# A change to a kernel

A Trainium2 kernel in raw Bass. Each change is traced through the code before it is run; then its result is given, and at the end why.

## The inputs

The reference program's inputs, by name, type and shape:

~~~text
x: float32 [128, 64, 128]
ctx_1024: float32 [128, 64, 128]
mask_BxS2_if1: int32 [128, 64]
mask_Bx1xSxS2_ik1: int32 [128, 1, 64, 64]
g_xattn: float32 [2]
g_ffn: float32 [2]
L0_xattn_Wq: float32 [128, 128]
L0_xattn_bq: float32 [128]
L0_xattn_Wk: float32 [128, 128]
L0_xattn_bk: float32 [128]
L0_xattn_Wv: float32 [128, 128]
L0_xattn_bv: float32 [128]
L0_xattn_Wo: float32 [128, 128]
L0_xattn_bo: float32 [128]
L0_ffn_gate_w: float32 [64, 128]
L0_ffn_gate_bias: float32 [64]
L0_ffn_eg_w: float32 [64, 64, 128]
L0_ffn_eu_w: float32 [64, 64, 128]
L0_ffn_ed_w: float32 [64, 128, 64]
L0_ffn_sg_w: float32 [128, 128]
L0_ffn_su_w: float32 [128, 128]
L0_ffn_sd_w: float32 [128, 128]
L1_xattn_Wq: float32 [128, 128]
L1_xattn_Wk: float32 [128, 128]
L1_xattn_Wv: float32 [128, 128]
L1_xattn_Wo: float32 [128, 128]
L1_xattn_bo: float32 [128]
L1_ffn_gate_w: float32 [8, 128]
L1_ffn_gate_up_proj: float32 [8, 1024, 128]
L1_ffn_down_proj: float32 [8, 128, 512]
~~~

## The kernel

This version passes the check below. Parts that the changes do not touch are left out, as marked.

~~~python
from contextlib import ExitStack
import numpy as np
import concourse.bass as bass
from concourse import mybir
F32 = mybir.dt.float32
F32R = mybir.dt.float32r
BF16 = mybir.dt.bfloat16
I32 = mybir.dt.int32
ACT = mybir.ActivationFunctionType
ALU = mybir.AluOpType
AX = mybir.AxisListType
P = 128
B, S, H = 128, 64, 128
HEADS, HD = 16, 8
HP = HEADS // 2
PAIRS = B * S // P
TILES = B * S // 512
NT = 4
# ... lines 19 to 34 left out
def need(eng, sem, value):
    if isinstance(value, int) and value <= 0:
        return
    eng.wait_ge(sem, value)
# ... lines 39 to 41 left out
    def n(self, k=0):
        return self.i * 2 + (self.off + k)
    def times(self, m, k=0, plus=0):
        return self.i * (2 * m) + (m * (self.off + k) + plus)
# ... lines 46 to 49 left out
    def has(self, k=0):
        return not isinstance(self.i, int) or 0 <= self.n(k) < self.count
# ... lines 52 to 59 left out
def build(nc, A, rotary, out):
# ... lines 61 to 66 left out
    with stack:
        def sb(name, shape, dt=F32):
            return stack.enter_context(nc.sbuf_tensor(name, shape, dt))
        def sem(name):
            return stack.enter_context(nc.semaphore(name))
        x_res = sb("x_res", [P, PAIRS, H])
        stats = sb("stats", [P, PAIRS, 6])
        mean = sb("mean", [P, PAIRS])
        rstd = sb("rstd", [P, PAIRS])
# ... lines 76 to 81 stand in the diff
        gates = sb("gates", [P, 4])
        tanh_g = sb("tanh_g", [P, 4])
        gw_nat = sb("gw_nat", [64, H])
        wqk = sb("wqk", [P, 4, H])
# ... lines 86 to 90 left out
        bias_rot = sb("bias_rot", [P, 2, 2, S])
        bias_v = sb("bias_v", [P, H])
# ... lines 93 to 98 left out
        w_nat = down[:, 0:4, :]
        wo_nat = down[:, 4:6, :].rearrange("p h (c g d) -> p h c g d", c=2, g=HP)
# ... lines 101 to 109 left out
        targets = sb("targets", [P, PAIRS, TOP1], I32)
# ... lines 111 to 119 left out
        arena = sb("arena", [P, 10480])
        spot = [0]
        def area(*shape, parts=P):
            size = int(np.prod(shape))
            view = arena[0:parts, spot[0]:spot[0] + size]
            spot[0] += size
            if len(shape) == 2:
                view = view.rearrange("p (a b) -> p a b", a=shape[0])
            elif len(shape) == 3:
                view = view.rearrange("p (a b c) -> p a b c", a=shape[0], b=shape[1])
# ... lines 130 to 142 stand in the diff
        row_max = [area(HEADS) for _ in range(2)]
        row_rsum = area(HEADS)
        heads_out = [area(2, HP, HD) for _ in range(2)]
        heads_t = area(P)
        assert spot[0] <= 10480, spot
        keep_in = [sb(f"keep_in{i}", [P, S], I32) for i in range(2)]
        masked = [sb(f"masked{i}", [P, 2, S], BF16) for i in range(2)]
        spot[0] = 0
        silu_g = [area(512) for _ in range(2)]
        gated = [area(512) for _ in range(2)]
        hidden = [area(512) for _ in range(4)]
# ... lines 154 to 195 left out
        b_hidden = [area(512) for _ in range(2)]
        b_hidden_t = [area(512) for _ in range(2)]
        b_y = [area(H) for _ in range(2)]
        y_in = [area(TOP1, NT, H) for _ in range(2)]
# ... lines 200 to 202 left out
        ps_s = stack.enter_context(nc.psum_tensor("ps_s", [P, 1024], F32))
        ps_t = stack.enter_context(nc.psum_tensor("ps_t", [P, 1024], F32))
        ps = [stack.enter_context(nc.psum_tensor(f"ps_{n}", [P, 512], F32)) for n in "abcd"]
        ps_a, ps_b, ps_c, ps_d = ps
        gate_ps = [ps_s[:, 0:512], ps_s[:, 512:1024]]
        up_ps = [ps_t[:, 0:512], ps_t[:, 512:1024]]
        weight_ps = [ps_a, ps_b]
        y_ps, misc_ps = ps_c, ps_d
        setup_ps = [ps_s[:, 0:512], ps_s[:, 512:1024], ps_t[:, 0:512], ps_t[:, 512:1024]]
# ... lines 212 to 215 left out
        consts = sem("consts_built")
        const_dma = sem("constants_loaded")
        x_in = [sem(f"x_loaded{c}") for c in range(4)]
        bias_link = sem("bias_rotated")
        out_done = sem("out_stored")
        tanh_done = sem("tanh_of_gates")
# ... lines 222 to 228 stand in the diff
                     "sentinels", "stats_done",
                     "x_norm", "x_turned", "x_hi", "x_lo", "logits", "squashed", "rt", "weights_turned", "weight_t",
                     "gate_up", "ce", "silu", "gated", "hidden", "down", "y_kept", "y_turned", "x_new"]
        only_rotary = ("bias_turned", "rot_terms", "rot_sum")
        sa = [{n: sem(f"a{L}_{n}") for n in names_attn if L == 0 or n not in only_rotary} for L in range(2)]
        names_sparse = ["stage0", "stage1", "stage2", "w_turned", "w_hi", "w_lo", "w_down", "router_turned",
                        "router", "router_in", "stats_done",
                        "x_norm", "x_turned", "x_t", "logits", "exp", "rt", "prefix", "rows", "scattered0",
# ... lines 237 to 239 left out
        sm = [{n: sem(f"m{L}_{n}") for n in (names_moe, names_sparse)[L]} for L in range(2)]
# ... lines 241 to 243 left out
        def attn_loads(eng, L, s):
# ... lines 245 to 247 left out
            for j, n in enumerate(("Wq", "Wk", "Wv", "Wo")):
                eng.dma_start(w_nat[:, j, :], W[n]).then_inc(s["small_in"], 16)
            bo = A[f"L{L}_xattn_bo"]
            eng.dma_start(bias_o[:], bo.partition_broadcast(P)).then_inc(s["small_in"], 16)
            if L == 0:
                eng.dma_start(bias_v[:], A["L0_xattn_bv"].partition_broadcast(P)).then_inc(s["small_in"], 16)
# ... lines 254 to 277 left out
        def stage_jobs(L):
            jobs = []
            if L == 0:
                for kind, w, shared in (("gate", "eg_w", "sg_w"), ("up", "eu_w", "su_w"), ("down", "ed_w", "sd_w")):
                    full, sh = A[f"L0_ffn_{w}"], A[f"L0_ffn_{shared}"]
                    for j in range(8):
                        if kind == "down":
                            src = full[8 * j:8 * j + 8].rearrange("e h i -> h e i")
                        else:
                            src = full[8 * j:8 * j + 8].rearrange("(c e) i h -> (e i) c h", e=2)
                        jobs.append((src, 4, kind, 4 * j))
                    jobs.append((sh, 1, kind, 32))
            else:
                gup, dp = A["L1_ffn_gate_up_proj"], A["L1_ffn_down_proj"]
                for kind in ("gate", "up", "down"):
                    for e in range(8):
                        if kind == "down":
                            src = dp[e]
                        else:
                            at = 512 * (kind == "up")
                            src = gup[e, at:at + 512, :].rearrange("(c p) h -> p c h", p=P)
                        jobs.append((src, 4, kind, 4 * e))
            return jobs
        def moe_loads(eng, L, m):
            if L == 1:
                eng.wait_ge(sm[0]["x_new"], TILES)
            E = LAYERS[L]["experts"]
# ... lines 305 to 308 left out
            for j, (src, n, kind, c) in enumerate(stage_jobs(L)):
                need(eng, m["w_turned"], j - 2)
                dst = stage[j % 3][:, 0:n, :]
                if kind == "down" and L == 0 and n == 4:
                    dst = dst.rearrange("p c (e i) -> p (c e) i", e=2)
                elif n == 1 or (kind == "down" and L == 1):
                    dst = dst.rearrange("p c h -> p (c h)")
                eng.dma_start(dst, src).then_inc(m[f"stage{j % 3}"], 16)
        def sparse_sync(eng, m):
            for par in range(2):
                eng.wait_ge(m[f"scattered{par}"], 16 * TOP1 * PAIRS // 2)
# ... lines 320 to 342 left out
        def _(sp):
# ... lines 344 to 349 left out
            sp.dma_start(rows_dram.rearrange("(n p) d -> p n d", p=P),
                         filler[:].unsqueeze(1).to_broadcast([P, BLOCKS, H + 1])).then_inc(fill_done, 16)
            attn_loads(sp, 1, sa[1])
            moe_loads(sp, 1, sm[1])
            attn_stream(sp, 1, sa[1])
            sparse_sync(sp, sm[1])
        def attn_pool(eng, L, s):
            g = nc.gpsimd
# ... lines 358 to 364 stand in the diff
            for i in range(2):
                for b in range(2):
                    g.memset(v_blocks[i][64 * b:64 * b + 64, :, b, 2 * HD:2 * HD + 1], 1.0).then_inc(s["cleared"], 1)
            eng.wait_ge(s["cleared"], 10)
            eng.wait_ge(s["attn_ready"], 1)
# ... lines 370 to 376 stand in the diff
                    par = p.parity()
# ... lines 378 to 396 stand in the diff
            eng.wait_ge(sa[L]["x_new"], PAIRS)
            eng.wait_ge(sa[L]["heads_t"], PAIRS)
            k = LAYERS[L]["topk"]
            n = LAYERS[L]["experts"]
# ... lines 401 to 404 left out
        def sparse_pool(eng, m):
            eng.wait_ge(fill_done, 16)
            def scatter_rows(p):
                par = p.parity()
                need(eng, m["rows"], p.n(1))
                nc.gpsimd.tensor_tensor(ticks[0:1, bass.ds(p.n(), 1)], one[:], one[:], ALU.add)
# ... lines 411 to 413 left out
            run_steps(eng, scatter_rows, 0, 2, PAIRS - 3, PAIRS - 1, PAIRS)
            def scatter_results(j):
                par = j.parity()
                need(eng, m["y_kept"], j.n(1))
                nc.gpsimd.tensor_tensor(ticks[0:1, bass.ds(j.n(PAIRS), 1)], one[:], one[:], ALU.add)
# ... lines 419 to 425 stand in the diff
            g = nc.gpsimd
            g.memset(ident[:], 0.0).then_inc(consts, 1)
            g.memset(head_mask[:], 1.0).then_inc(consts, 1)
            g.memset(spread[:], 0.0).then_inc(consts, 1)
            g.memset(future[:], 1.0).then_inc(consts, 1)
            g.memset(one[:], 1.0).then_inc(consts, 1)
            g.memset(wo[:], 0.0).then_inc(consts, 1)
            g.memset(earlier[:], 1.0).then_inc(consts, 1)
            g.memset(all_ones[:], 1.0).then_inc(consts, 1)
            g.memset(filler[:], 0.0).then_inc(consts, 1)
            count_up = arena[:, 0:BLOCKS].bitcast(I32)
            g.iota(count_up, [[1, BLOCKS]], channel_multiplier=0).then_inc(consts, 1)
            g.iota(spare_row[:], [[P, BLOCKS]], base=TOP1 * TOKENS, channel_multiplier=1).then_inc(consts, 1)
            for k in range(TOP1):
                g.iota(targets[:, :, k], [[P, PAIRS]], base=k * TOKENS, channel_multiplier=1).then_inc(consts, 1)
            pool.wait_ge(consts, 13)
            g.tensor_copy(number[:], count_up).then_inc(consts, 1)
            g.iota(filler[:, H:H + 1].bitcast(I32), [[1, 1]], base=NO_ROW, channel_multiplier=0)\
             .then_inc(consts, 1)
            g.affine_select(out=earlier[:], in_=earlier[:], compare_op=ALU.is_ge, fill=0.0, base=-1,
                            pattern=[[1, P]], channel_multiplier=-1).then_inc(consts, 1)
            g.affine_select(out=ident[:], in_=ident[:], compare_op=ALU.not_equal, fill=1.0, base=0,
                            pattern=[[-1, P]], channel_multiplier=1).then_inc(consts, 1)
            g.affine_select(out=head_mask[:], in_=head_mask[:], compare_op=ALU.is_ge, fill=0.0, base=0,
                            pattern=[[-HD, HEADS]], channel_multiplier=1).then_inc(consts, 1)
            g.affine_select(out=spread[:], in_=spread[:], compare_op=ALU.not_equal, fill=MASKED, base=0,
                            pattern=[[0, 2], [-1, S]], channel_multiplier=1).then_inc(consts, 1)
            g.affine_select(out=future[:], in_=future[:], compare_op=ALU.is_ge, fill=0.0, base=-1,
                            pattern=[[S, 2], [1, S]], channel_multiplier=-1).then_inc(consts, 1)
            pool.wait_ge(consts, 20)
            g.tensor_scalar(descend[:], number[:, 0:E1], -1.0, float(E1), ALU.mult, ALU.add).then_inc(consts, 1)
            g.affine_select(out=head_mask[:], in_=head_mask[:], compare_op=ALU.is_ge, fill=0.0, base=HD - 1,
# ... lines 458 to 463 stand in the diff
            attn_pool(pool, 1, sa[1])
            sparse_pool(pool, sm[1])
        RT = (30, 24)
        def attn_pe_setup(eng, L, s):
            t = nc.tensor
            if L == 0:
                eng.wait_ge(consts, CONSTS)
# ... lines 471 to 473 left out
            for j in range(3):
                mm = t.transpose(ps_a[:, P * j:P * j + P], w_nat[:, j, :], ident[:])
            mm.then_inc(s["w_turned"], 1)
            eng.wait_ge(s["wo_arranged"], 2)
            for j in range(2):
                mm = t.transpose(ps_b[:, P * j:P * j + P], wo_nat[:, j].rearrange("p c g d -> p (c g d)"), ident[:])
            mm.then_inc(s["w_turned"], 1)
            if L == 0:
                eng.wait_ge(s["bias_turned"], 4)
                for j in range(4):
                    mm = t.matmul(ps_c[:, j:j + 1], bias_perm[0:1, j // 2, j % 2, :], one[0:1, 0:1],
                                  start=True, stop=True)
                mm.then_inc(s["w_turned"], 1)
        def attn_pe(eng, L, s):
            t = nc.tensor
            eng.wait_ge(s["attn_ready"], 1)
            eng.wait_ge(s["cleared"], 10)
# ... lines 491 to 509 stand in the diff
                    need(eng, s["x_mid"], p.n(-2))
                    t.transpose(ps_d[:, 0:P], heads_out[par].rearrange("p b g d -> p (b g d)"), ident[:])\
                     .then_inc(s["heads_turned"], 1)
                if p.has(-1):
                    need(eng, s["exp"], p.n())
                    need(eng, s["probs_t"], p.n(-1))
                    q = p.parity(-1)
                    for hp in range(HP):
                        mm = t.transpose(ps_t[:, P * hp:P * hp + P],
                                         scores[q][:, hp].rearrange("p b k -> p (b k)"), ident[:])
                    mm.then_inc(s["p_turned"], 1)
                if p.has(-2):
                    need(eng, s["heads_t"], p.n(-1))
                    for b in range(2):
                        rows = slice(S * b, S * b + S)
                        for h in range(2):
                            mm = t.matmul(ps_d[rows, P:2 * P], heads_t[:, S * h:S * h + S], wo[:, b, h, :],
                                          start=(h == 0), stop=(h == 1))
                    mm.then_inc(s["y"], 1)
                if p.has(1):
                    need(eng, s["xc_t"], p.n(2))
                    need(eng, s["v_blocks"], p.times(2, 1))
                    t.matmul(ps_c[:, 0:P], xc_t[p.parity(1)][:, 1, :], wv[:], start=True, stop=True)\
                     .then_inc(s["v_projected"], 1)
                if p.has(3):
                    q = p.parity(3)
                    need(eng, s["x_norm"], p.n(4))
                    need(eng, s[f"ctx{q}"], p.of_parity(16, 3))
                    need(eng, s["heads_out"], p.times(2, -1))
                    need(eng, s["xc_t"], p.n(3))
                    t.transpose(ps_a[:, 0:P], x_norm[q], ident[:])
# ... lines 541 to 547 stand in the diff
                    mm.then_inc(s["projected"], 1)
                if p.has(-1):
                    q = p.parity(-1)
                    need(eng, s["probs_t"], p.n())
                    need(eng, s["v_blocks"], p.times(2))
# ... lines 553 to 556 left out
                    for hp in range(HP):
                        mm = t.matmul(ps_a[:, 34 * hp:34 * hp + 34], probs_t[:, hp, :],
                                      v_blocks[q][:, hp].rearrange("p b c -> p (b c)"), start=True, stop=True)
                    mm.then_inc(s["pv"], 1)
            run_steps(eng, step, -3, 4, 59, PAIRS + 1, PAIRS)
        def moe_pe_setup(eng, L, m):
            t = nc.tensor
            E = LAYERS[L]["experts"]
            eng.wait_ge(m["router_in"], 32 if L == 0 else 16)
            t.transpose(misc_ps[:, 0:E], gw_nat[0:E, :], ident[0:E, 0:E]).then_inc(m["router_turned"], 1)
            for j, (_, n, kind, c) in enumerate(stage_jobs(L)):
                eng.wait_ge(m[f"stage{j % 3}"], 16 * (j // 3 + 1))
                kept = [i for i in range(j) if i % 4 == j % 4]
                if kept:
                    jobs = stage_jobs(L)[:kept[-1] + 1]
                    need(eng, m["w_lo"], sum(k != "down" for _, _, k, _ in jobs))
                    need(eng, m["w_down"], sum(k == "down" for _, _, k, _ in jobs))
                for q in range(n):
                    mm = t.transpose(setup_ps[j % 4][:, P * q:P * q + P], stage[j % 3][:, q, :], ident[:])
                mm.then_inc(m["w_turned"], 1)
        def moe_chunks(L):
            return LAYERS[L]["chunks"]
        def run_tiles(eng, L, slot):
            C = moe_chunks(L)
# ... lines 581 to 592 left out
        def ahead(L, t, c, k):
            C = moe_chunks(L)
# ... lines 595 to 605 left out
        def moe_pe(eng, L, m):
# ... lines 607 to 609 left out
            rows = 2 * E
            def hook(name, t):
                if name == "turn_y" and (t.has(-1)):
                    need(eng, m["y_kept"], t.n())
                    need(eng, m["weight_t"], t.n(1))
                    for q in range(NT):
                        mm = t_.transpose(misc_ps[:, P * q:P * q + P], y_t[:, P * q:P * q + P], ident[:])
# ... lines 617 to 620 left out
                if name == "turn_x":
# ... lines 622 to 624 left out
                    for q in range(NT):
                        mm = t_.transpose(misc_ps[:, P * q:P * q + P], xm_norm[:, q, :], ident[:])
                    mm.then_inc(m["x_turned"], 1)
                if name == "logits":
                    need(eng, m["x_lo"], t.n(2))
                    for q in range(NT):
                        toks = slice(P * q, P * q + P)
                        for n, (a, b) in enumerate(((x_hi, router_hi), (x_lo, router_hi), (x_hi, router_lo))):
                            mm = t_.matmul(misc_ps[:, E * q:E * q + E], a[par][:, toks], b[:, 0:E],
                                           start=(n == 0), stop=(n == 2))
                    mm.then_inc(m["logits"], 1)
                if name == "turn_weights":
                    need(eng, m["rt"], t.times(RT[L], 2))
                    for q in range(NT):
                        mm = t_.transpose(misc_ps[0:rows, P * q:P * q + P], weight_cat[:, q, 0:rows].bitcast(F32),
                                          ident[:])
                    mm.then_inc(m["weights_turned"], 1)
            def gate_up(t, c):
# ... lines 643 to 649 left out
                for dst, hi, lo in ((gate_ps[k], gate_hi, gate_lo), (up_ps[k], up_hi, up_lo)):
                    t_.matmul(dst, hi[:, c, :], x_hi[par][:], start=True, stop=False)
                    t_.matmul(dst, hi[:, c, :], x_lo[par][:], start=False, stop=False)
                    mm = t_.matmul(dst, lo[:, c, :], x_hi[par][:], start=False, stop=True)
# ... lines 654 to 695 left out
            for q in range(NT):
                mm = t_.transpose(misc_ps[:, P * q:P * q + P], y_t[:, P * q:P * q + P], ident[:])
            mm.then_inc(m["y_turned"], 1)
        def sparse_pe(eng, m):
            t_ = nc.tensor
            def turn_and_route(t):
                par = t.parity()
                if t.has():
                    need(eng, m["x_norm"], t.n(1))
                    need(eng, m["x_t"], t.n(-1))
                    for q in range(NT):
                        mm = t_.transpose(gate_ps[par][:, P * q:P * q + P], d_x[par][:, q, :], ident[:])
                    mm.then_inc(m["x_turned"], 1)
                if t.has(-1):
                    need(eng, m["x_t"], t.n())
                    q0 = t.parity(-1)
                    for q in range(NT):
                        mm = t_.matmul(misc_ps[:, bass.ds(t.times(NT * E1, -1, E1 * q), E1)], d_xt[q0][:, q, :],
# ... lines 714 to 729 left out
            def step(j):
                par = j.parity()
                turn_rows(Step(j.i, j.off + 1, BLOCKS))
                if j.has():
# ... lines 734 to 737 left out
                    for dst, hi, lo in ((gate_ps[par], gate_hi, gate_lo), (up_ps[par], up_hi, up_lo)):
# ... lines 739 to 742 left out
                        mm = t_.matmul(dst, x_hi[par][:, 0:P], w_lo, start=False, stop=True)
                    mm.then_inc(m["gate_up"], 1)
                if j.has(-1):
                    need(eng, m["hidden"], j.n())
                    need(eng, m["h_t"], j.n(-1))
                    for c in range(4):
                        mm = t_.transpose(ps_a[:, P * c:P * c + P], b_hidden[j.parity(-1)][:, P * c:P * c + P],
                                          ident[:])
                    mm.then_inc(m["h_turned"], 1)
                if j.has(-2):
# ... lines 753 to 755 left out
                    for c in range(4):
                        mm = t_.matmul(ps_b[:, 0:P], b_hidden_t[par][:, P * c:P * c + P],
                                       down[:, bass.ds(first + c, 1), :].squeeze(1), start=(c == 0), stop=(c == 3))
                    mm.then_inc(m["y"], 1)
# ... lines 760 to 762 left out
        def _(pe):
# ... lines 764 to 771 left out
        def attn_act(eng, L, s):
# ... lines 773 to 775 left out
            def step(p):
                par = p.parity()
                if p.has(-2):
                    need(eng, s["heads_turned"], p.n(-1))
                    need(eng, s["y"], p.n(-2))
                    a.copy(heads_t, ps_d[:, 0:P]).then_inc(s["heads_t"], 1)
                if p.has(-1):
                    need(eng, s["p_turned"], p.n())
                    need(eng, s["pv"], p.n(-1))
                    a.copy(probs_t.rearrange("p a b -> p (a b)"), ps_t[:]).then_inc(s["probs_t"], 1)
                if p.has(3):
                    need(eng, s["turned_in"], p.n(4))
                    need(eng, s["v_projected"], p.n(2))
                    a.copy(xc_t[p.parity(3)].rearrange("p a b -> p (a b)"), ps_a[:, 0:2 * P]).then_inc(s["xc_t"], 1)
# ... lines 790 to 797 stand in the diff
                    a.activation(flat, flat, ACT.Exp, scale=scale).then_inc(s["exp"], 1)
            run_steps(eng, step, -3, 4, 59, PAIRS + 1, PAIRS)
        def moe_act_setup(eng, L, m):
            a = nc.scalar
            E = LAYERS[L]["experts"]
            eng.wait_ge(m["router_turned"], 1)
            if L == 0:
                a.copy(router_hi[:, 0:E], misc_ps[:, 0:E]).then_inc(m["router_hi"], 1)
            else:
                a.copy(router[:], misc_ps[:, 0:E]).then_inc(m["router"], 1)
            for j, (_, n, kind, c) in enumerate(stage_jobs(L)):
                eng.wait_ge(m["w_turned"], j + 1)
                dst = {"gate": gate_hi, "up": up_hi, "down": down}[kind]
                ins = a.copy(dst[:, c:c + n, :].rearrange("p c h -> p (c h)"), setup_ps[j % 4][:, 0:P * n])
                ins.then_inc(m["w_down" if kind == "down" else "w_hi"], 1)
        def moe_act(eng, L, m):
            a = nc.scalar
            cfg = LAYERS[L]
            C, E = cfg["chunks"], cfg["experts"]
            def hook(name, t):
                if name == "keep_y" and t.has(-1):
                    need(eng, m["down"], t.times(C))
                    need(eng, m["y_turned"], t.n(-1))
                    a.copy(y_t, y_ps[:]).then_inc(m["y_kept"], 1)
# ... lines 822 to 824 left out
                if name == "x_hi":
                    need(eng, m["x_turned"], t.n(2))
                    need(eng, m["gate_up"], t.times(C))
                    a.copy(x_hi[par][:], misc_ps[:]).then_inc(m["x_hi"], 1)
# ... lines 829 to 861 left out
        def sparse_act(eng, m):
# ... lines 863 to 877 left out
            def step(j):
# ... lines 879 to 883 left out
                if j.has(-1):
                    need(eng, m["h_turned"], j.n())
                    need(eng, m["y"], j.n(-3))
                    a.copy(b_hidden_t[j.parity(-1)], ps_a[:]).then_inc(m["h_t"], 1)
# ... lines 888 to 890 left out
        def _(act):
# ... lines 892 to 898 left out
        def layer_norm_scales(eng, s, k):
            v = nc.vector
            eng.wait_ge(s["stats_done"], PAIRS)
            me, qe, mo, qo = stats[:, :, 1], stats[:, :, 2], stats[:, :, 4], stats[:, :, 5]
            v.tensor_tensor(ln_tmp[:, 0, :], me, mo, ALU.subtract).then_inc(norm_link, 1)
            v.tensor_tensor(ln_tmp[:, 1, :], qe, qo, ALU.add).then_inc(norm_link, 1)
            v.tensor_tensor(mean[:], me, mo, ALU.add).then_inc(norm_link, 1)
            eng.wait_ge(norm_link, 7 * k + 3)
            v.scalar_tensor_tensor(ln_tmp[:, 2, :], ln_tmp[:, 0, :], 0.25, ln_tmp[:, 0, :], ALU.mult, ALU.mult)\
             .then_inc(norm_link, 1)
            v.tensor_scalar(mean[:], mean[:], 0.5, None, ALU.mult).then_inc(norm_link, 1)
            v.tensor_scalar(ln_tmp[:, 1, :], ln_tmp[:, 1, :], 1.0 / H, EPS, ALU.mult, ALU.add)\
             .then_inc(norm_link, 1)
            eng.wait_ge(norm_link, 7 * k + 6)
            v.tensor_tensor(ln_tmp[:, 2, :], ln_tmp[:, 2, :], ln_tmp[:, 1, :], ALU.add).then_inc(var_done, 1)
# ... lines 914 to 916 left out
        def attn_dve_setup(eng, L, s):
            v = nc.vector
            eng.wait_ge(s["small_in"], SMALL[L])
            if L == 0:
# ... lines 921 to 927 stand in the diff
            if L == 0:
                for j in range(2):
                    src = ps_a[:, P * j:P * j + P].rearrange("p (h j r) -> p h r j", h=HEADS, r=2)
                    for half in range(2):
                        for ab in range(2):
                            dst = wqk[:, 2 * ab + j, :].rearrange("p (h r j) -> p h r j", h=HEADS, r=2)
                            v.tensor_copy(dst[:, :, half, :], src[:, :, (half + ab) % 2, :])
                rows = bias_row.rearrange("p q (h j r) -> p q h r j", h=HEADS, r=2)
                for ab in range(2):
                    for half in range(2):
                        dst = bias_perm[:, ab].rearrange("p q (h r j) -> p q h r j", h=HEADS, r=2)
                        for q in range(2):
                            ins = v.tensor_copy(dst[:, q, :, half, :], rows[:, q, :, (half + ab) % 2, :])
                        ins.then_inc(s["bias_turned"], 1)
# ... lines 942 to 945 left out
            eng.wait_ge(consts, CONSTS)
            for b in range(2):
                rows = slice(S * b, S * b + S)
                v.tensor_scalar(wo[rows, b].rearrange("p a b -> p (a b)"), ps_b[rows, 0:2 * P],
                                tanh_g[rows, L:L + 1], None, ALU.mult)
            last = v.tensor_scalar(bias_o[:], bias_o[:], tanh_g[:, L:L + 1], None, ALU.mult)
            if L == 0:
                eng.wait_ge(s["w_turned"], 3)
                eng.wait_ge(const_dma, 16)
                v.tensor_copy(bias_col[:], ps_c[:, 0:4]).then_inc(bias_link, 1)
# ... lines 956 to 967 left out
        def moe_dve_setup(eng, L, m):
            v = nc.vector
            E = LAYERS[L]["experts"]
# ... lines 971 to 975 left out
            v.tensor_tensor(pick[:, 0:E], ident[:, 0:E], ident[:, E:2 * E], ALU.add).then_inc(m["pick"], 1)
# ... lines 977 to 979 left out
            v.tensor_copy(select[:, 0:E * width].rearrange("p (e m) -> p e m", e=E),
                          pick[:, 0:E].unsqueeze(2).to_broadcast([P, E, width])).then_inc(m["select"], 1)
# ... lines 982 to 984 left out
        def split_weights(eng, L, m):
            v = nc.vector
            n_lo = 0
            for j, (_, n, kind, c) in enumerate(stage_jobs(L)):
# ... lines 989 to 993 left out
                v.tensor_tensor(lo[:, c:c + n, :].rearrange("p c h -> p (c h)"), setup_ps[j % 4][:, 0:P * n],
                                hi[:, c:c + n, :].bitcast(F32).rearrange("p c h -> p (c h)"), ALU.subtract)\
                 .then_inc(m["w_lo"], 1)
        def attn_dve(eng, L, s):
# ... lines 998 to 1000 left out
            eng.wait_ge(s["cleared"], 10)
            def step(p):
                par = p.parity()
                if p.has():
                    need(eng, s["qk"], p.n(1))
                    v.tensor_reduce(row_max[par], ps_s[:].rearrange("p (r k) -> p r k", k=S), AX.X, ALU.max)\
                     .then_inc(s["row_max"], 1)
                if p.has(4):
                    need(eng, s["turned_in"], p.n(3))
                    v.tensor_scalar(x_norm[par], x_res[:, bass.ds(p.n(4), 1), :].squeeze(1),
                                    mean[:, bass.ds(p.n(4), 1)], rstd[:, bass.ds(p.n(4), 1)],
                                    ALU.subtract, ALU.mult).then_inc(s["x_norm"], 1)
# ... lines 1013 to 1021 stand in the diff
                    row = x_res[:, bass.ds(p.n(-2), 1), :].squeeze(1)
                    v.tensor_tensor(row, ps_d[:, P:2 * P], row, ALU.add).then_inc(s["x_mid"], 1)
                if p.has(-3):
                    need(eng, s["x_new"], p.n(-2))
                    v.bn_stats(stats[:, bass.ds(p.n(-3), 1), :].squeeze(1),
                               x_res[:, bass.ds(p.n(-3), 1), :].squeeze(1)).then_inc(m["stats_done"], 1)
                if p.has(1):
                    q = p.parity(1)
                    need(eng, s[f"keep{q}"], p.of_parity(32 if L == 0 else 16, 1))
                    need(eng, s["qk"], p.n())
                    for b in range(2):
                        rows = slice(S * b, S * b + S)
                        if L == 0:
                            ins = v.scalar_tensor_tensor(masked[q][rows, b, :], keep_in[q][rows, :], 0.0,
                                                         future[rows, b, :], ALU.is_equal, ALU.max)
                        else:
                            ins = v.tensor_scalar(masked[q][rows, b, :], keep_in[q][rows, :], 0.0, None, ALU.is_equal)
                        ins.then_inc(s["masked"], 1)
                if L == 0 and p.has(2):
                    need(eng, s["projected"], p.n(3))
                    need(eng, s["rot_sum"], p.n(2))
                    v.tensor_tensor(rot_terms, ps_b[:].rearrange("p (a q t) -> p a q t", a=2, q=2),
                                    cos_sin[:].rearrange("p a b s -> p a (b s)").unsqueeze(2)
                                    .to_broadcast([P, 2, 2, P]), ALU.mult).then_inc(s["rot_terms"], 1)
                if p.has(1):
                    q = p.parity(1)
                    need(eng, s["v_projected"], p.n(2))
# ... lines 1049 to 1065 stand in the diff
                    q = p.parity(-1)
                    need(eng, s["pv"], p.n())
                    need(eng, s["heads_out"], p.times(2, -1))
                    sums = ps_a[:, 0:34 * HP].rearrange("p (r c) -> p r c", c=2 * HD + 1)
                    v.reciprocal(row_rsum, sums[:, :, 2 * HD]).then_inc(s["rsum"], 1)
                    need(eng, s["rsum"], p.n())
                    need(eng, s["heads_turned"], p.n(-2))
                    for h in range(2):
                        rows = slice(S * h, S * h + S)
                        src = ps_a[rows, 0:34 * HP].rearrange("p (g b c) -> p g b c", g=HP, b=2)
                        v.tensor_tensor(heads_out[q][rows].rearrange("p b g d -> p g b d"),
                                        src[:, :, :, HD * h:HD * h + HD],
                                        row_rsum[rows].rearrange("p (g b) -> p g b", g=HP).unsqueeze(3)
                                        .to_broadcast([S, HP, 2, HD]), ALU.mult).then_inc(s["heads_out"], 1)
            run_steps(eng, step, -4, 4, 59, PAIRS + 2, PAIRS)
        def moe_dve(eng, L, m):
            v = nc.vector
            cfg = LAYERS[L]
            C, E, K = cfg["chunks"], cfg["experts"], cfg["topk"]
# ... lines 1085 to 1089 left out
            def keep_keys(dst, n):
# ... lines 1091 to 1162 left out
            def x_out(t):
                need(eng, m["y_turned"], t.n())
                rows = x_res[:, bass.ds(t.times(NT, -1), NT), :]
# ... lines 1166 to 1175 left out
            def hook(c, t):
# ... lines 1177 to 1183 left out
                if c == 4:
                    need(eng, m["x_turned"], t.n(1))
                    for q in range(NT):
                        n = t.times(NT, 1, q)
                        ins = v.tensor_scalar(xm_norm[:, q, :], x_res[:, bass.ds(n, 1), :].squeeze(1),
# ... lines 1189 to 1205 left out
            def gate_times_up(t, c):
# ... lines 1207 to 1209 left out
                if c >= cfg["weighted"]:
                    dst = hidden[(t.off * C + c) % cfg["hbufs"]]
# ... lines 1212 to 1356 left out
                v.tensor_copy(slot_now[par][:], slots[:, bass.ds(p.n(), 1), :].squeeze(1)).then_inc(m["rows"], 1)
# ... lines 1358 to 1431 left out
~~~

## The check

Each version is built for the chip and then run in the instruction-level simulator with its race detector on. The run must end, and the outputs must be finite and agree with the reference within bounds. A version can fail by a data race, a semaphore race, a deadlock, NaN or inf, wrong values, a read of memory that it has not written, or a refusal by the build. The simulator fills memory that was never written with NaN and refuses most reads of bytes that still belong to an earlier tile.

## Change 1, to the kernel above

~~~diff
--- before.py
+++ after.py
@@ -76,6 +76,7 @@
         ln_tmp = sb("ln_tmp", [P, 3, PAIRS])
         ident = sb("ident", [P, P])
         head_mask = sb("head_mask", [P, HEADS])
+        half_mask = sb("half_mask", [P, HP])
         spread = sb("spread", [P, 2, S], BF16)
         future = sb("future", [P, 2, S])
         cos_sin = sb("cos_sin", [P, 2, 2, S])
@@ -130,13 +131,14 @@
             elif len(shape) == 4:
                 view = view.rearrange("p (a b c d) -> p a b c d", a=shape[0], b=shape[1], c=shape[2])
             return view
-        q_blocks = [area(HP, 2, 2, S) for _ in range(2)]
+        q_halves = [area(2, 2, S) for _ in range(2)]
+        k_blocks = [area(2, HP, S) for _ in range(2)]
         scores = [area(HP, 2, S) for _ in range(2)]
         probs_t = area(HP, P)
         x_norm = [area(H) for _ in range(2)]
         ctx_in = [area(H) for _ in range(2)]
         xc_t = [area(2, P) for _ in range(2)]
-        qk_rot = [area(2, P) for _ in range(2)]
+        k_rot = [area(P) for _ in range(2)]
         v_blocks = [area(HP, 2, 2 * HD + 1) for _ in range(2)]
         rot_terms = area(2, 2, P)
         rot_sum = area(2, P)
@@ -222,7 +224,7 @@
         names_attn = ["small_in", "w_turned", "wo_arranged", "bias_turned", "attn_ready",
                       "stats_done", "cleared",
                       "x_norm", "ctx0", "ctx1", "keep0", "keep1", "turned_in", "xc_t", "projected", "v_projected", "rot_terms",
-                      "rot_sum", "qk_rot", "q_blocks", "v_blocks", "masked", "qk", "row_max", "shifted", "exp",
+                      "rot_sum", "q_halves", "k_rot", "k_blocks", "v_blocks", "masked", "qk", "row_max", "shifted", "exp",
                       "p_turned", "probs_t", "pv", "rsum", "heads_out", "heads_turned", "heads_t", "y", "x_mid",
                       "x_new"]
         names_moe = ["stage0", "stage1", "stage2", "w_turned", "w_hi", "w_lo", "w_down", "router_turned", "router_hi", "pick", "select", "router_in",
@@ -358,7 +360,7 @@
             if L == 1:
                 eng.wait_ge(sm[0]["x_new"], TILES)
             for i in range(2):
-                g.memset(q_blocks[i], 0.0).then_inc(s["cleared"], 1)
+                g.memset(q_halves[i], 0.0).then_inc(s["cleared"], 1)
                 g.memset(v_blocks[i], 0.0).then_inc(s["cleared"], 1)
                 g.memset(masked[i][:], 0.0).then_inc(s["cleared"], 1)
             eng.wait_ge(s["cleared"], 6)
@@ -370,7 +372,7 @@
             def step(p):
                 if p.has(-2):
                     need(eng, s["x_mid"], p.n(-1))
-                    need(eng, s["q_blocks"], p.times(8, 2) if p.has(1) else 8 * PAIRS)
+                    need(eng, s["k_blocks"], p.times(2, 2) if p.has(1) else 2 * PAIRS)
                     row = x_res[:, bass.ds(p.n(-2), 1), :].squeeze(1)
                     g.tensor_tensor(row, row, bias_o[:], ALU.add).then_inc(s["x_new"], 1)
                 if p.has(2):
@@ -378,19 +380,24 @@
                     if L == 0:
                         need(eng, s["rot_sum"], p.n(3))
                         need(eng, s["qk"], p.n(1))
-                        need(eng, s["q_blocks"], p.times(8, 2))
-                        g.tensor_tensor(qk_rot[par], rot_sum, bias_rot[:].rearrange("p a b s -> p a (b s)"),
-                                        ALU.add).then_inc(s["qk_rot"], 1)
-                    need(eng, s["qk_rot"], p.n(3))
+                        need(eng, s["k_blocks"], p.times(2, 2))
+                        g.tensor_tensor(k_rot[par], rot_sum[:, 1, :], bias_rot[:, 1].rearrange("p b s -> p (b s)"),
+                                        ALU.add).then_inc(s["k_rot"], 1)
+                        need(eng, s["k_rot"], p.n(3))
+                        for half in range(2):
+                            rows = slice(S * half, S * half + S)
+                            g.tensor_tensor(q_halves[par][rows, :, half, :],
+                                            rot_sum[rows, 0, :].rearrange("p (b s) -> p b s", b=2),
+                                            bias_rot[rows, 0], ALU.add).then_inc(s["q_halves"], 1)
+                        need(eng, s["q_halves"], p.times(2, 3))
+                    need(eng, s["k_rot"], p.n(3))
                     need(eng, s["qk"], p.n(1))
                     need(eng, s["x_new"], p.n(-1))
-                    for hp in range(HP):
-                        rows = slice(32 * (hp // 2), 32 * (hp // 2) + 32)
-                        g.tensor_tensor(q_blocks[par][rows, hp].rearrange("p b h s -> p h b s"),
-                                        qk_rot[par][rows, 0, :].rearrange("p (b s) -> p b s", b=2).unsqueeze(1)
-                                        .to_broadcast([32, 2, 2, S]),
-                                        head_mask[rows, 2 * hp:2 * hp + 2].unsqueeze(2).unsqueeze(3)
-                                        .to_broadcast([32, 2, 2, S]), ALU.mult).then_inc(s["q_blocks"], 1)
+                    for b in range(2):
+                        g.tensor_tensor(k_blocks[par][:, b],
+                                        k_rot[par][:, S * b:S * b + S].unsqueeze(1).to_broadcast([P, HP, S]),
+                                        half_mask[:].unsqueeze(2).to_broadcast([P, HP, S]), ALU.mult)\
+                         .then_inc(s["k_blocks"], 1)
             run_steps(eng, step, -2, 4, 59, PAIRS + 1, PAIRS)
         def moe_pool(eng, L, m):
             g = nc.gpsimd
@@ -419,7 +426,7 @@
                 eng.indirect_dma_start(y_dram, bass.IndirectOffsetOnAxis(ap=target_now[par][:, 0:1], axis=0),
                                        b_y[par], None).then_inc(m[f"y_out{par}"], 16)
             run_steps(eng, scatter_results, 0, 2, BLOCKS - 3, BLOCKS - 1, BLOCKS)
-        CONSTS = 23
+        CONSTS = 24
         RT_PICKED, RT_DONE = 17, 57
         @block.gpsimd
         def _(pool):
@@ -458,6 +465,8 @@
                             pattern=[[HD, HEADS]], channel_multiplier=-1).then_inc(consts, 1)
             g.affine_select(out=spread[:], in_=spread[:], compare_op=ALU.not_equal, fill=MASKED, base=-S,
                             pattern=[[0, 2], [-1, S]], channel_multiplier=1).then_inc(consts, 1)
+            pool.wait_ge(consts, CONSTS - 1)
+            g.tensor_tensor(half_mask[:], head_mask[:, 0:HP], head_mask[:, HP:HEADS], ALU.add).then_inc(consts, 1)
             pool.wait_ge(consts, CONSTS)
             attn_pool(pool, 0, sa[0])
             moe_pool(pool, 0, sm[0])
@@ -491,19 +500,17 @@
             def step(p):
                 par = p.parity()
                 if p.has():
-                    need(eng, s["q_blocks"], p.times(8, 1))
+                    need(eng, s["q_halves"], p.times(2, 1))
+                    need(eng, s["k_blocks"], p.times(2, 1))
                     need(eng, s["masked"], p.times(2, 1))
                     need(eng, s["shifted"], p.n())
-                    for half in range(2):
-                        t.matmul(ps_s[:, 512 * half:512 * half + 512], spread[:].rearrange("p a s -> p (a s)"),
-                                 masked[par][:].rearrange("p b k -> p (b k)").unsqueeze(1).to_broadcast([P, 4, P]),
+                    for b in range(2):
+                        t.matmul(ps_s[:, 512 * b:512 * b + 512], spread[:].rearrange("p a s -> p (a s)"),
+                                 masked[par][:, b, :].unsqueeze(1).to_broadcast([P, HP, S]),
                                  start=True, stop=True, skip_group_check=True)
-                        for n in range(8):
-                            hp, b = 4 * half + n // 2, n % 2
-                            mm = t.matmul(ps_s[:, P * hp + S * b:P * hp + S * b + S],
-                                          q_blocks[par][:, hp, b].rearrange("p h s -> p (h s)"),
-                                          qk_rot[par][:, 1, S * b:S * b + S], start=False, stop=True,
-                                          skip_group_check=True)
+                        mm = t.matmul(ps_s[:, 512 * b:512 * b + 512], q_halves[par][:, b].rearrange("p h s -> p (h s)"),
+                                      k_blocks[par][:, b].rearrange("p g k -> p (g k)"), start=False, stop=True,
+                                      skip_group_check=True)
                     mm.then_inc(s["qk"], 1)
                 if p.has(-2):
                     need(eng, s["heads_out"], p.times(2, -1))
@@ -541,7 +548,7 @@
                     t.transpose(ps_a[:, P:2 * P], ctx_in[q], ident[:]).then_inc(s["turned_in"], 1)
                 if p.has(2):
                     need(eng, s["xc_t"], p.n(3))
-                    need(eng, s["rot_terms" if L == 0 else "qk_rot"], p.n(2))
+                    need(eng, s["rot_terms" if L == 0 else "k_rot"], p.n(2))
                     for j in range(4 if L == 0 else 2):
                         mm = t.matmul(ps_b[:, P * j:P * j + P], wqk[:, j, :], xc_t[par][:, j % 2, :],
                                       start=True, stop=True)
@@ -790,8 +797,12 @@
                 if L == 1 and p.has(2):
                     need(eng, s["projected"], p.n(3))
                     need(eng, s["qk"], p.n(1))
-                    a.copy(qk_rot[par].rearrange("p a b -> p (a b)"), ps_b[:, 0:2 * P])\
-                     .then_inc(s["qk_rot"], 1)
+                    for half in range(2):
+                        rows = slice(S * half, S * half + S)
+                        a.copy(q_halves[par][rows, :, half, :], ps_b[rows, 0:P].rearrange("p (b s) -> p b s", b=2))\
+                         .then_inc(s["q_halves"], 1)
+                    need(eng, s["k_blocks"], p.times(2, 1))
+                    a.copy(k_rot[par], ps_b[:, P:2 * P]).then_inc(s["k_rot"], 1)
                 if p.has():
                     need(eng, s["shifted"], p.n(1))
                     flat = scores[par].rearrange("p g b k -> p (g b k)")
@@ -921,7 +932,7 @@
                 eng.wait_ge(tanh_done, 1)
             else:
                 eng.wait_ge(sm[0]["x_new"], TILES)
-            by_head = w_nat[:, 3, :].rearrange("p (g h d) -> p h g d", g=HP, h=2)
+            by_head = w_nat[:, 3, :].rearrange("p (h g d) -> p h g d", g=HP, h=2)
             for copy in range(2):
                 v.tensor_copy(wo_nat[:, :, copy], by_head).then_inc(s["wo_arranged"], 1)
             eng.wait_ge(s["w_turned"], 1)
@@ -1013,9 +1024,10 @@
                 if p.has():
                     need(eng, s["row_max"], p.n(1))
                     need(eng, s["p_turned"], p.n(-1))
-                    v.tensor_tensor(scores[par].rearrange("p g b k -> p (g b) k"),
-                                    ps_s[:].rearrange("p (r k) -> p r k", k=S),
-                                    row_max[par].unsqueeze(2).to_broadcast([P, HEADS, S]), ALU.subtract)\
+                    v.tensor_tensor(scores[par].rearrange("p g b k -> p b g k"),
+                                    ps_s[:].rearrange("p (b g k) -> p b g k", b=2, g=HP),
+                                    row_max[par].rearrange("p (b g) -> p b g", b=2).unsqueeze(3)
+                                    .to_broadcast([P, 2, HP, S]), ALU.subtract)\
                      .then_inc(s["shifted"], 1)
                 if p.has(-2):
                     need(eng, s["y"], p.n(-1))
@@ -1049,17 +1061,18 @@
                     need(eng, s["pv"], p.n())
                     for b in range(2):
                         rows = slice(S * b, S * b + S)
-                        dst = v_blocks[q][rows, :, b, 0:2 * HD]
-                        src = ps_c[rows, 0:P].rearrange("p (g c) -> p g c", g=HP)
+                        dst = v_blocks[q][rows, :, b, 0:2 * HD].rearrange("p g (h d) -> p g h d", h=2)
+                        src = ps_c[rows, 0:P].rearrange("p (h g d) -> p g h d", g=HP, h=2)
                         if L == 0:
-                            ins = v.tensor_tensor(dst, src, bias_v[rows, :].rearrange("p (g c) -> p g c", g=HP),
+                            ins = v.tensor_tensor(dst, src, bias_v[rows, :]
+                                                  .rearrange("p (h g d) -> p g h d", g=HP, h=2),
                                                   ALU.add)
                         else:
                             ins = v.tensor_copy(dst, src)
                         ins.then_inc(s["v_blocks"], 1)
                 if L == 0 and p.has(2):
                     need(eng, s["rot_terms"], p.n(3))
-                    need(eng, s["qk_rot"], p.n(2))
+                    need(eng, s["k_rot"], p.n(2))
                     v.tensor_tensor(rot_sum, rot_terms[:, 0], rot_terms[:, 1], ALU.add)\
                      .then_inc(s["rot_sum"], 1)
                 if p.has(-1):
~~~

### Trace

1. Hunks in order.
 - `half_mask` [P,8] is new in SBUF.
 - Arena: `q_blocks` and `qk_rot` become `q_halves` [2,2,S], `k_blocks` [2,HP,S] and `k_rot` [P], two of each.
 - Names: `q_halves`, `k_rot`, `k_blocks` replace `qk_rot`, `q_blocks`.
 - Pool: memset of `q_halves`; the x_new wait moves to `k_blocks`; step `p.has(2)` is rewritten.
 - `CONSTS` 23 to 24, with the `half_mask` add.
 - PE: the qk matmuls (both banks of `ps_s`) and the `projected` wait on `k_rot`.
 - ACT, L=1: three copies out of `ps_b`.
 - DVE: `by_head` order, `shifted` view, `v_blocks` view, and the `rot_sum` wait on `k_rot`.

2. Space. Old arena: 4096 + 2048 + 1024 + 256 + 256 + 512 + 512 + 544 + 512 + 256 + 32 + 16 + 256 + 128 = 10448. New: 512 for `q_halves`, 2048 for `k_blocks`, 256 for `k_rot` in place of 4096 and 512, so 8656. The assert against 10480 holds. `half_mask` adds 32 bytes per partition.

3. Do the constants count to 24? With the wait for 13 after nine memsets and the iotas, TOP1 is 2. Seven more give 20; `descend`, the second `head_mask` select and the second `spread` select give 23. `pool.wait_ge(consts, CONSTS - 1)` therefore orders both `head_mask` selects before the add, and the add makes 24. `half_mask[p,g]` is 1 where p lies in head g or head 8+g.

4. Scores. `q_halves[par][:, b]` as stationary is [128, (h s)], nonzero only where partition half equals h. Moving `k_blocks[par][:, b]` is [128, (g k)], 512 wide, one bank. Output row (h,s), column (g,k) therefore sums exactly head 8h+g. The mask matmul uses `masked[par][:, b, :]`, whose other 64 rows stay zero from the memset, and opens each bank with start=True; the second adds to all 512 columns. The 512-column limit of one bank, which the Trainium skill gives on its PSUM page, is met.

5. Does the head regrouping hold to the end? `ps_s` is (b g k), and so is `row_max`, read as `"p (b g) -> p b g"`. The `shifted` output goes to `scores` through `p b g k`, three free dims, so `scores` stays (g b k). `v_blocks` takes column 64h+8g+d into (g, h d). `heads_out` picks `HD * h` in rows h, and `by_head` reads `(h g d)`. All agree on head 8h+g; `wo` rows (b g d) match `heads_t`. Values are right if the order is.

6. L=1, ACT now writes `q_halves`, which Pool memsets. Is the memset first? ACT waits `projected`, which PE increments after `eng.wait_ge(s["cleared"], 10)`. Six memsets and four memsets of ones still make 10. Ordered.

7. L=1, `k_rot[par]` for pair p+2 overwrites pair p. Its readers are the `k_blocks` products of pair p, and ACT waits `need(eng, s["k_blocks"], p.times(2, 1))`, 2(p+1), before the copy. `q_halves[par]` was last read by qk of pair p, covered by `p.n(1)`. `ps_b` is refilled after `k_rot` p+2, and that copy follows the two `q_halves` copies on ACT, whose queue is strict FIFO.

8. Cycle in L=1? ACT step p wants `k_blocks` through pair p, produced at Pool step p−2 from `k_rot` of pair p, copied at ACT step p−2, with qk p−1. Nothing points forward. Pool's x_new wait, 2(p+2), asks for pairs up to p+1, which earlier Pool steps produced; the tail wants 128 = 2·64.

9. L=0, Pool step p, pair p+2: it waits `rot_sum` p+3, `qk` p+1 and `k_blocks` 2(p+2). Then `g.tensor_tensor(k_rot[par], rot_sum[:, 1, :], ...)` increments `k_rot`; Pool waits `need(eng, s["k_rot"], p.n(3))`; and only then come two `q_halves` adds that read `rot_sum[rows, 0, :]`. `k_blocks` follows after the waits on `q_halves`, `k_rot`, `qk` and `x_new`. Writers of `q_halves[par]` and `k_blocks[par]` are held off PE's reads of pair p by qk p+1.

10. `rot_sum = area(2, P)` has one copy, with no index. DVE rewrites it for pair p+2 after `need(eng, s["rot_terms"], p.n(3))` and `need(eng, s["k_rot"], p.n(2))`. In the old kernel the single `qk_rot` add was the only reader, so its increment meant that `rot_sum` was free. Now does `k_rot` ≥ p+2 cover all readers of pair p+1? It covers the read of `rot_sum[:, 1, :]` only. The reads of `rot_sum[rows, 0, :]` for pair p+1 are issued after that very increment has been seen by Pool.

11. First trips. DVE p=−2 writes pair 0, `rot_sum` becomes 1. Pool p=−2 adds `k_rot` (1), waits for it, issues the two `q_halves` adds of pair 0. DVE p=−1 writes pair 1 once `rot_terms` is 2 and `k_rot` is 1. Nothing in that set mentions `q_halves`.

12. Could another DVE wait order it? At p=−1 `p.has()` is false, so no `qk` p+1 wait. `need(eng, s["qk"], p.n())` under has(1) is 0 and is skipped. `v_projected` 1 and `projected` 2 come from PE, which for `projected` of pair 1 waits `xc_t` 2 and `rot_terms` 1 only. `masked` waits a DMA. None passes through Pool's `q_halves`.

13. Middle trip, p=30. DVE has seen qk 31, which PE issued after `q_halves` 62, that is pairs 0 to 30. The reads at risk are those of pair 31, counts 63 and 64. `need(eng, s["x_new"], p.n(-2))` is 28, pair 27, added at Pool step 29 before that step's `q_halves` adds. `projected` of pair 32 on PE comes after qk 30, again only `q_halves` 62. `y` and `x_mid` lag further. So the write for pair 32 and the Pool read of pair 31 remain unordered. Last such trip, p=61, writing pair 63: qk 62 in place, `q_halves` pair 62 unwaited; the same gap.

14. Does timing matter? Pool's adds cannot start before `k_rot` is up, and DVE may write at that same value. No chain of waits exists on any schedule. L=1 has no `rot_sum`, so the fault is confined to layer 0.

15. Remaining places. In L=0 PE refills `ps_b` after `rot_terms`, DVE's own read of it, so that is closed. `bias_rot[rows, 0]` is [64,2,64] on the same partitions as the other input and output, legal on Pool, with no PSUM operand. MoE reuse of the shifted arena follows x_new of all pairs, which every attention access of the last pair precedes; the left-out MoE areas are not judged.

16. Weighing. The arithmetic, counts, shapes and L=1 ordering hold. The one fault is the write-after-read on `rot_sum`: the DVE waits for `k_rot`, but two later Pool reads of the q half are announced by `q_halves`. It is unordered from pair 1 of layer 0, and the race detector should report it before any value is compared. The forecast is a data race in SBUF.

Verdict before the run: it fails with a data race (chance of passing: 4 in 100).

### Result

The version failed with a data race.

~~~text
RaceCondition: Single-core race (core 0)
WRITE(arena) without proper synchronization with prior op READ(arena) which is Pool instruction #41, but this WRITE is only synchronized with Pool instructions through #40.
Prior Instruction I-519 :  PL TensorTensor wait:S[a0_k_rot]>=1 out=[dt.float32@arena_set:[[10480, 64], [128, 2], [1, 64]]] in=[dt.float32@arena_set+7968:[[10480, 64], [1, 128]], dt.float32@bias_rot_set:[[256, 64], [1, 128]]] op=AluOpType.add  update:S[a0_q_halves]++1
Current Instruction I-7477 : DVE TensorTensor wait:S[a0_k_rot]>=1 out=[dt.float32@arena_set+7968:[[10480, 128], [1, 256]]] in=[dt.float32@arena_set+7456:[[10480, 128], [1, 256]], dt.float32@arena_set+7712:[[10480, 128], [1, 256]]] op=AluOpType.add  update:S[a0_rot_sum]++1
~~~

## Trying a fix

Step 10 found it: DVE I-7477 writes `rot_sum` at arena+7968 after a_0 `k_rot` 1, ordered only through Pool #40, while Pool #41, I-519, still reads it and announces that on `q_halves`. The write must also wait for both `q_halves` adds of every earlier pair.

~~~diff
--- before.py
+++ after.py
@@ -1074,4 +1074,5 @@
                     need(eng, s["rot_terms"], p.n(3))
                     need(eng, s["k_rot"], p.n(2))
+                    need(eng, s["q_halves"], p.times(2, 2))
                     v.tensor_tensor(rot_sum, rot_terms[:, 0], rot_terms[:, 1], ALU.add)\
                      .then_inc(s["rot_sum"], 1)
~~~

Before pair p+2 is written, the new wait asks for 2(p+2) increments, which are both adds of all pairs through p+1. At p=−2 it is zero and skipped. Pool issues those adds right after its own `k_rot` wait, so no forward dependency and no deadlock appears. Space and totals are unchanged. The remaining risk is a second fault in layer 1 or in a left-out arena reuse, hidden by the early stop. Chance of passing: 88 in 100.

The patched version passed the check.

The pass confirms that the added wait closes the reported gap and that nothing else trips the check; the patched version was not run on a chip. It cures the fault. The kept `k_rot` wait adds no order, since Pool waits for that count before issuing the `q_halves` adds. Given up is only the overlap of the DVE write with those reads. In the cause, `a_0` should read `a0`. No other printed place needs the same repair.

## Why change 1 failed

The deciding rule comes from the code and the message: a wait covers only reads that finished before the increment it counts, and `rot_sum` has one copy. Before the change one add read both halves, so its `qk_rot` increment protected the next write.

A chip could be harmed: the Trainium skill's architecture page says engines run in parallel and meet only through semaphores, so pair 1's q could enter pair 0's (not run).

The trace in hindsight. The forecast before the first run was right, by the real cause. Step 10 decided it, asking whether `k_rot` covers every reader of the single `rot_sum`; step 11 gave the reported pair.

Step 12 is false in one number: "under has(1) is 0 and is skipped". At p=-1, `p.n()` is -1; `need` returns on it, so the conclusion stands. In step 13, "after qk 30" fits `q_halves` 62 only if 30 names the pair; as a count, like the qk 31 beside it, it is 31, and the conclusion is the same.

Recounted and sound: 10448 and 8656 in step 2, 24 constants in step 3, and in step 13 qk 31, `q_halves` 62, counts 63 and 64. The message's offset 7968 agrees with the new arena layout.

Step 3 infers TOP1 as 2 from the printed wait for 13 (nine memsets, two other iotas and TOP1 more), since its definition is left out, and step 15 leans on unprinted MoE code. The patched version's pass settles for the checker that the rest is ordered.

To carry over. When one reader of a single-copy buffer is split into several instructions with different semaphores, check that the next writer is ordered, directly or through a chain of waits, after every one of them, not only after the first through its renamed semaphore.
